# A change to a kernel

A Trainium2 kernel in raw Bass. Each change is traced through the code before it is run; then its result is given, and at the end why.

## The inputs

From the reference program:

~~~python
kernel_name = 'mk_gnn_resnorm_d2_gnn_r8_903ce2'
~~~

The reference program's inputs, by name, type and shape:

~~~text
x: float32 [6250, 128]
src: int32 [106250]
dst: int32 [106250]
edge_attr_4: float32 [106250, 4]
edge_attr_8: float32 [106250, 8]
L0_gnn_w_ih: float32 [512, 128]
L0_gnn_w_hh: float32 [512, 128]
L0_gnn_b_ih: float32 [512]
L0_gnn_b_hh: float32 [512]
L0_gnn_w_lin: float32 [128, 128]
L0_gnn_b_lin: float32 [128]
L1_gnn_W_up_s: float32 [32, 32]
L1_gnn_W_up_v: float32 [32, 32]
L1_gnn_A1: float32 [8, 64]
L1_gnn_b1: float32 [64]
L1_gnn_A2: float32 [64, 64]
L1_gnn_b2: float32 [64]
L1_gnn_A3: float32 [64, 128]
L1_gnn_W_out_s: float32 [64, 32]
L1_gnn_W_out_v: float32 [64, 32]
~~~

## The kernel

This version passes the check below. Parts that the changes do not touch are left out, as marked.

~~~python
from contextlib import ExitStack
import numpy as np
import concourse.bass as bass
from concourse import mybir
F32 = mybir.dt.float32
I32 = mybir.dt.int32
BF16 = mybir.dt.bfloat16
ALU = mybir.AluOpType
ACT = mybir.ActivationFunctionType
P = 128
NODES, DIM, HID = 6250, 128, 128
EDGES = 106250
STEPS = EDGES // NODES
MUL = 32
NODE_TILES = -(-NODES // P)
NODE_COLS = NODE_TILES * P
LAST_ROWS = NODES - (NODE_TILES - 1) * P
CHUNK = 512
CHUNKS = [(c, min(CHUNK, NODE_COLS - c)) for c in range(0, NODE_COLS, CHUNK)]
NCH = len(CHUNKS)
WORK = [(t, c) for t in range(STEPS) for c in range(NCH)]
GATES = (0, 2, 1, 3)
GROUP = 8
HALF = GROUP // 2
SUPER = 64
EDGE_TILES = -(-(-(-EDGES // P)) // SUPER) * SUPER
NGROUP = EDGE_TILES // GROUP
WIN = 80
ROUNDS = -(-NODES // WIN)
TURN = ROUNDS * WIN
FAR = 1 << 24
PAIR = (4, 6, 7)
def window_bases():
    centre = (np.arange(EDGE_TILES) + 0.5) * P * NODES / EDGES
    base = np.clip(np.rint(centre - WIN / 2), 0, None).astype(int)
    width = max(base[g * GROUP + GROUP - 1] - base[g * GROUP] for g in range(NGROUP)) + WIN
    width += width % 2
    base = np.minimum(base, TURN - width)
    return base, width
BASE, GWIDTH = window_bases()
def build(nc, t):
    ctx = ExitStack()
    with ctx:
        def sb(name, shape, dt=F32, scope=ctx):
            return scope.enter_context(nc.sbuf_tensor(name, shape, dt))
        def ps(name, shape, dt=F32, scope=ctx):
            return scope.enter_context(nc.psum_tensor(name, shape, dt))
        def sem(name):
            return ctx.enter_context(nc.semaphore(name))
        x1 = sb("x1", [P, NODE_TILES, DIM])
        dst = sb("dst", [P, EDGE_TILES])
        rel = sb("rel", [P, EDGE_TILES])
        base_row = sb("base_row", [P, EDGE_TILES])
        src_index = sb("src_index", [P, EDGE_TILES], I32)
        attr = sb("attr", [P, 4, EDGE_TILES])
        node_iota = sb("node_iota", [P, WIN])
        ones = sb("ones", [P, P])
        ident = sb("ident", [P, P])
        eps = sb("eps", [P, 1])
# ... lines 60 to 68 left out
        zeros = sb("zeros", [P, 3 * GWIDTH], BF16)
# ... lines 70 to 72 left out
        banks = [ps(f"bank{i}", [P, 512]) for i in range(8)]
        s_const = sem("s_const")
        s_wait = [sem(f"s_gather{i}") for i in range(4)]
        with ExitStack() as scope:
            w_ih = sb("w_ih", [P, 4 * HID], scope=scope)
            w_hh = sb("w_hh", [P, 4 * HID], scope=scope)
            bias2 = sb("bias2", [P, 8], scope=scope)
            bias = sb("bias", [P, 4], scope=scope)
            seq_index = sb("seq_index", [P, NODE_TILES * STEPS], I32, scope=scope)
            dst_int = sb("dst_int", [P, EDGE_TILES], I32, scope=scope)
            inside = sb("inside", [P, EDGE_TILES], scope=scope)
            inside2 = sb("inside2", [P, EDGE_TILES], scope=scope)
            count = sb("count", [P, 1], scope=scope)
            missed = sb("missed", [1, 1], scope=scope)
            hidden = sb("hidden", [P, NODE_COLS], scope=scope)
            cell = sb("cell", [P, NODE_COLS], scope=scope)
            rows = sb("rows", [P, 4, 4, DIM], scope=scope)
            xt = sb("xt", [P, 2, CHUNK], scope=scope)
            act = sb("act", [P, 2, 4, CHUNK], scope=scope)
            tanh_c = sb("tanh_c", [P, 2, CHUNK], scope=scope)
            prod_ig = sb("prod_ig", [P, CHUNK], scope=scope)
            prod_fc = sb("prod_fc", [P, CHUNK], scope=scope)
            s_idx, s_wts, s_rest = sem("s_idx"), sem("s_wts"), sem("s_rest")
            s_turned, s_xt = sem("s_turned"), sem("s_xt")
            s_gate, s_act = sem("s_gate"), sem("s_act")
            s_cell, s_tanh, s_hidden = sem("s_cell"), sem("s_tanh"), sem("s_hidden")
            s_ig, s_fc, s_bias, s_prep = sem("s_ig"), sem("s_fc"), sem("s_bias"), sem("s_prep")
            s_count = sem("s_count")
            s_set = sem("s_set")
            turned_bank = [banks[6], banks[7]]
            gate_bank = banks[:6]
            with nc.Block() as block:
                @block.sync
                def _(sp):
                    sp.dma_start(seq_index[:], t["seq_index"]).then_inc(s_idx, 16)
                    for tile, name in ((ident, "ident"), (w_ih, "w_ih"), (w_hh, "w_hh"), (bias2, "bias2")):
                        sp.dma_start(tile[:], t[name]).then_inc(s_wts, 16)
                    sp.dma_start(dst_int[:], t["dst"]).then_inc(s_const, 16)
                    sp.dma_start(base_row[:], t["base_row"]).then_inc(s_const, 16)
                    sp.dma_start(node_iota[:], t["node_iota"]).then_inc(s_rest, 16)
                    sp.dma_start(x1[:].rearrange("p a d -> p (a d)"), t["x_nodes"]).then_inc(s_rest, 16)
                    sp.dma_start(src_index[:], t["src"]).then_inc(s_rest, 16)
                    sp.dma_start(attr[:].rearrange("p k e -> p (k e)"), t["attr4"]).then_inc(s_rest, 16)
                    for tile, name in ((w_up, "w_up"), (a1, "a1"), (a2, "a2"), (a3, "a3"), (b12, "b12"),
                                       (w_out, "w_out"), (w_lin, "w_lin"), (b_lin, "b_lin")):
                        sp.dma_start(tile[:], t[name]).then_inc(s_rest, 16)
                    sp.wait_ge(s_rest, 16 * 12)
                @block.gpsimd
                def _(pool):
                    pool.memset(ones[:], 1.0).then_inc(s_set, 1)
                    pool.memset(eps[:], 1e-5).then_inc(s_set, 1)
                    pool.memset(zeros[:], 0.0).then_inc(s_set, 1)
                    pool.wait_ge(s_idx, 16)
                    landed = [0] * 4
                    for k, (step, c) in enumerate(WORK):
                        if k >= 4:
                            pool.wait_ge(s_turned, k - 3)
                        c0, width = CHUNKS[c]
                        for j in range(width // P):
                            col = (c0 // P + j) * STEPS + step
                            pool.indirect_dma_start(
                                out=rows[:, k % 4, j, :], out_offset=None, in_=t["x"],
                                in_offset=bass.IndirectOffsetOnAxis(ap=seq_index[:, col:col + 1], axis=0),
                            ).then_inc(s_wait[k % 4], 16)
                @block.tensor
                def _(pe):
                    landed = [0] * 4
                    def turn(k):
                        c0, width = CHUNKS[WORK[k][1]]
                        landed[k % 4] += 16 * (width // P)
                        pe.wait_ge(s_wait[k % 4], landed[k % 4])
                        if k >= 2:
                            pe.wait_ge(s_xt, k - 1)
                        for j in range(width // P):
                            last = pe.transpose(turned_bank[k % 2][:, j * P:(j + 1) * P],
                                                rows[:, k % 4, j, :], ident[:])
                        last.then_inc(s_turned, 1)
                    pe.wait_ge(s_wts, 64)
                    turn(0)
                    for k, (step, c) in enumerate(WORK):
                        if k + 1 < len(WORK):
                            turn(k + 1)
                        c0, width = CHUNKS[c]
                        pe.wait_ge(s_xt, k + 1)
                        for q, gate in enumerate(GATES):
                            n = 4 * k + q
                            if n >= 6:
                                pe.wait_ge(s_act, n - 5)
                            out = gate_bank[n % 6][:, 0:width]
                            last = pe.matmul(out, w_ih[:, gate * HID:(gate + 1) * HID], xt[:, k % 2, 0:width],
                                             start=True, stop=(step == 0))
                            if step:
                                if q == 0:
                                    pe.wait_ge(s_hidden, k - NCH + 1)
                                last = pe.matmul(out, w_hh[:, gate * HID:(gate + 1) * HID],
                                                 hidden[:, c0:c0 + width], start=False, stop=True)
                            last.then_inc(s_gate, 1)
                    pe.wait_ge(s_prep, 5)
                    pe.wait_ge(s_set, 1)
                    pe.matmul(turned_bank[0][0:1, 0:1], count[:], ones[:, 0:1], start=True, stop=True).then_inc(s_count, 1)
                @block.scalar
                def _(act_e):
                    def tanh_cell(k):
                        c0, width = CHUNKS[WORK[k][1]]
                        act_e.wait_ge(s_cell, k + 1)
                        if k >= 2:
                            act_e.wait_ge(s_hidden, k - 1)
                        act_e.activation(tanh_c[:, k % 2, 0:width], cell[:, c0:c0 + width],
                                         ACT.Tanh).then_inc(s_tanh, 1)
                    act_e.wait_ge(s_bias, 1)
                    for k, (step, c) in enumerate(WORK):
                        width = CHUNKS[c][1]
                        for q, gate in enumerate(GATES):
                            n = 4 * k + q
                            if q == 0 and k >= 2:
                                act_e.wait_ge(s_hidden, k - 1)
                            act_e.wait_ge(s_gate, n + 1)
                            act_e.activation(act[:, k % 2, gate, 0:width], gate_bank[n % 6][:, 0:width],
                                             ACT.Tanh if gate == 2 else ACT.Sigmoid,
                                             bias=bias[:, gate:gate + 1]).then_inc(s_act, 1)
                        if k:
                            tanh_cell(k - 1)
                    tanh_cell(len(WORK) - 1)
                @block.vector
                def _(dve):
                    def copy_turned(k):
                        width = CHUNKS[WORK[k][1]][1]
                        dve.wait_ge(s_turned, k + 1)
                        if k >= 2:
                            dve.wait_ge(s_gate, 4 * (k - 1))
                        dve.tensor_copy(xt[:, k % 2, 0:width], turned_bank[k % 2][:, 0:width]).then_inc(s_xt, 1)
                    def new_hidden(k):
                        c0, width = CHUNKS[WORK[k][1]]
                        dve.wait_ge(s_tanh, k + 1)
                        dve.tensor_tensor(hidden[:, c0:c0 + width], act[:, k % 2, 3, 0:width],
                                          tanh_c[:, k % 2, 0:width], ALU.mult).then_inc(s_hidden, 1)
                    dve.wait_ge(s_wts, 64)
                    dve.tensor_tensor(bias[:], bias2[:, 0:4], bias2[:, 4:8], ALU.add).then_inc(s_bias, 1)
                    copy_turned(0)
                    for k, (step, c) in enumerate(WORK):
                        c0, width = CHUNKS[c]
                        if k + 1 < len(WORK):
                            copy_turned(k + 1)
                        if k:
                            new_hidden(k - 1)
                        here = cell[:, c0:c0 + width]
                        gates = act[:, k % 2, :, 0:width]
                        if step == 0:
                            dve.wait_ge(s_act, 4 * k + 2)
                            dve.tensor_tensor(here, gates[:, 0], gates[:, 2], ALU.mult).then_inc(s_cell, 1)
                            dve.wait_ge(s_act, 4 * k + 4)
                            continue
                        n = k - NCH + 1
                        dve.wait_ge(s_act, 4 * k + 2)
                        dve.wait_ge(s_cell, k)
                        dve.tensor_tensor(prod_ig[:, 0:width], gates[:, 0], gates[:, 2], ALU.mult).then_inc(s_ig, 1)
                        dve.wait_ge(s_act, 4 * k + 3)
                        dve.tensor_tensor(prod_fc[:, 0:width], gates[:, 1], here, ALU.mult).then_inc(s_fc, 1)
                        dve.wait_ge(s_ig, n)
                        dve.wait_ge(s_fc, n)
                        dve.tensor_tensor(here, prod_ig[:, 0:width], prod_fc[:, 0:width], ALU.add).then_inc(s_cell, 1)
                        dve.wait_ge(s_act, 4 * k + 4)
                    new_hidden(len(WORK) - 1)
                    dve.wait_ge(s_const, 32)
                    dve.tensor_copy(dst[:], dst_int[:]).then_inc(s_prep, 1)
                    dve.wait_ge(s_prep, 1)
                    dve.tensor_tensor(rel[:], dst[:], base_row[:], ALU.subtract).then_inc(s_prep, 1)
                    dve.wait_ge(s_prep, 2)
                    dve.tensor_scalar(inside[:], rel[:], 0.0, None, ALU.is_ge).then_inc(s_prep, 1)
                    dve.wait_ge(s_prep, 3)
                    dve.scalar_tensor_tensor(inside2[:], rel[:], float(WIN), inside[:], ALU.is_lt,
                                             ALU.mult).then_inc(s_prep, 1)
                    dve.wait_ge(s_prep, 4)
                    dve.tensor_reduce(count[:], inside2[:], mybir.AxisListType.X, ALU.add).then_inc(s_prep, 1)
                    dve.wait_ge(s_count, 1)
                    dve.tensor_scalar(missed[:], turned_bank[0][0:1, 0:1], float(EDGES), float(ROUNDS - 1),
                                      ALU.is_lt, ALU.mult).then_inc(s_prep, 1)
                    dve.wait_ge(s_prep, 6)
                    dve.tensor_scalar(rounds_word[:], missed[:], 1.0, None, ALU.add).then_inc(s_prep, 1)
                    dve.wait_ge(s_prep, 7)
            x1t = sb("x1t", [P, 2, P], scope=scope)
            up = sb("up", [P, 4, P], scope=scope)
# ... lines 255 to 258 left out
            with nc.Block() as block:
                @block.tensor
                def _(pe):
                    for n in range(NODE_TILES):
                        if n >= 4:
                            pe.wait_ge(s_sum, n - 3)
                        out = banks[n % 4][:, 0:P]
                        pe.matmul(out, hidden[:, n * P:(n + 1) * P], w_lin[:], start=True, stop=False)
                        pe.matmul(out, ones[0:1, :], b_lin[:], start=False, stop=True).then_inc(s_po, 1)
                    for n in range(NODE_TILES):
                        pe.wait_ge(s_norm, n + 1)
                        if n >= 2:
                            pe.wait_ge(s_x1c, n - 1)
                        pe.transpose(banks[4 + n % 2][:, 0:P], x1[:, n, :], ident[:]).then_inc(s_x1t, 1)
                        pe.wait_ge(s_x1c, n + 1)
                        if n >= 2:
                            pe.wait_ge(s_up, n - 1)
                        pe.matmul(banks[6 + n % 2][:, 0:P], x1t[:, n % 2, :], w_up[:],
                                  start=True, stop=True).then_inc(s_upp, 1)
                @block.vector
                def _(dve):
                    for n in range(NODE_TILES):
                        dve.wait_ge(s_po, n + 1)
                        dve.tensor_tensor(x1[:, n, :], banks[n % 4][:, 0:P], x1[:, n, :], ALU.add).then_inc(s_sum, 1)
                        dve.wait_ge(s_sum, n + 1)
                        dve.bn_stats(stats[:, n, :], x1[:, n, :]).then_inc(s_st, 1)
                        dve.wait_ge(s_st, n + 1)
                        dve.bn_aggr(moments[:, n, :], stats[:, n, :]).then_inc(s_mom, 1)
                    dve.wait_ge(s_sqrt, 1)
                    dve.reciprocal(rstd[:], rstd[:]).then_inc(s_rstd, 1)
                    dve.wait_ge(s_rstd, 1)
                    for n in range(NODE_TILES):
                        dve.tensor_scalar(x1[:, n, :], x1[:, n, :], moments[:, n, 0:1], rstd[:, n:n + 1],
                                          ALU.subtract, ALU.mult).then_inc(s_norm, 1)
# ... lines 293 to 299 left out
                def _(act_e):
                    act_e.wait_ge(s_mom, NODE_TILES)
                    act_e.activation(rstd[:], moments[:, :, 1], ACT.Sqrt, bias=eps[:]).then_inc(s_sqrt, 1)
                    for n in range(NODE_TILES):
                        act_e.wait_ge(s_x1t, n + 1)
                        if n >= 2:
                            act_e.wait_ge(s_upp, n - 1)
                        act_e.activation(x1t[:, n % 2, :], banks[4 + n % 2][:, 0:P], ACT.Copy).then_inc(s_x1c, 1)
                        if n:
                            projected(act_e, n - 1)
                    projected(act_e, NODE_TILES - 1)
                @block.sync
                def _(sp):
                    for n in range(NODE_TILES):
                        sp.wait_ge(s_up, n + 1)
                        sp.dma_start(t["table"][n * P:(n + 1) * P, :], up[:, n % 4, :]).then_inc(s_table[n % 4], 16)
                    for i in range(4):
                        sp.wait_ge(s_table[i], 16 * len(range(i, NODE_TILES, 4)))
        acc = sb("acc", [P, 3, TURN])
        feats = sb("feats", [P, 2, 512])
        h1 = sb("h1", [P, 2, 512])
        h2 = sb("h2", [P, 2, 512])
        sender = sb("sender", [P, 4, HALF, P])
        msg = sb("msg", [P, 2, HALF, 9, MUL])
        select = sb("select", [P, 2, HALF, 4, WIN])
        wrap = sb("wrap", [P, EDGE_TILES])
        e_rel, e_zero, e_turn = sem("e_rel"), sem("e_zero"), sem("e_turn")
        e_feats = [sem("e_feats0"), sem("e_feats1")]
        e_gather = [sem(f"e_gather{i}") for i in range(4)]
        e_p1, e_h1, e_p2, e_h2, e_w = (sem(n) for n in ("e_p1", "e_h1", "e_p2", "e_h2", "e_w"))
        e_sel, e_msg, e_half, e_group, e_acc = (sem(n) for n in ("e_sel", "e_msg", "e_half", "e_group", "e_acc"))
        e_sems = [e_rel, e_zero, e_turn, *e_feats, *e_gather, e_p1, e_h1, e_p2, e_h2, e_w,
                  e_sel, e_msg, e_half, e_group, e_acc]
        p1_bank, p2_bank = banks[0], banks[1]
        weight_bank, acc_bank = banks[2:5], banks[5:7]
        NHALF = 2 * NGROUP
        with nc.Block() as block:
            @block.gpsimd
            def _(pool):
                pool.memset(acc[:].rearrange("p a b -> p (a b)"), 0.0).then_inc(e_zero, 1)
                pool.wait_ge(e_zero, 1)
                pool.sem_clear(e_zero)
        rounds = nc.values_load(rounds_word[0:1, 0:1], min_val=1, max_val=ROUNDS)
        with nc.Fori(0, rounds):
            with nc.Block() as block:
                @block.sync
                def _(sp):
                    for s in range(EDGE_TILES // SUPER):
                        if s >= 2:
                            sp.wait_ge(e_p1, GROUP * (s - 1))
                        sp.dma_start(feats[:, s % 2, :], t["attr8"][s]).then_inc(e_feats[s % 2], 16)
                @block.gpsimd
                def _(pool):
                    for hg in range(NHALF):
                        if hg >= 4:
                            pool.wait_ge(e_msg, hg - 3)
                        for j in range(HALF):
                            tile = hg * HALF + j
                            pool.indirect_dma_start(
                                out=sender[:, hg % 4, j, :], out_offset=None, in_=t["table"],
                                in_offset=bass.IndirectOffsetOnAxis(ap=src_index[:, tile:tile + 1], axis=0),
                            ).then_inc(e_gather[hg % 4], 16)
                @block.tensor
                def _(pe):
# ... lines 364 to 394 left out
                    def sum_receivers(hg):
                        g, half = divmod(hg, 2)
                        bank = acc_bank[g % 2]
                        if half == 0:
                            if g >= 2:
                                pe.wait_ge(e_acc, g - 1)
                            pe.matmul(bank[:, 0:3 * GWIDTH], zeros[:, 0:P], zeros[:], start=True, stop=False,
                                      skip_group_check=True)
                        pe.wait_ge(e_sel, hg + 1)
                        pe.wait_ge(e_msg, hg + 1)
                        for j in range(HALF):
                            tile = hg * HALF + j
                            off = int(BASE[tile] - BASE[g * GROUP])
# ... lines 408 to 431 left out
                def _(act_e):
                    def silu1(g):
                        if g >= NGROUP:
                            return
                        act_e.wait_ge(e_p1, g + 1)
                        if g >= 2:
                            act_e.wait_ge(e_p2, g - 1)
                        act_e.activation(h1[:, g % 2, :], p1_bank[:], ACT.Silu, bias=b12[:, 0:1]).then_inc(e_h1, 1)
                    def silu2(g):
                        if g >= NGROUP:
                            return
                        act_e.wait_ge(e_p2, g + 1)
                        if g >= 2:
                            act_e.wait_ge(e_w, 2 * (g - 1))
                        act_e.activation(h2[:, g % 2, :], p2_bank[:], ACT.Silu, bias=b12[:, 1:2]).then_inc(e_h2, 1)
                    silu1(0)
                    for g in range(NGROUP):
                        silu1(g + 1)
                        silu2(g)
                @block.vector
                def _(dve):
                    dve.tensor_tensor(rel[:], dst[:], base_row[:], ALU.subtract).then_inc(e_rel, 1)
                    dve.wait_ge(e_rel, 1)
                    def selections(hg):
                        if hg >= NHALF:
                            return
                        if hg >= 2:
                            dve.wait_ge(e_half, hg - 1)
                        for j in range(HALF):
                            tile = hg * HALF + j
                            for k in range(4):
                                last = dve.tensor_scalar(select[:, hg % 2, j, k, :], node_iota[:],
                                                         rel[:, tile:tile + 1], attr[:, k, tile:tile + 1],
                                                         ALU.is_equal, ALU.mult)
                        last.then_inc(e_sel, 1)
                    def messages(hg):
                        dve.wait_ge(e_w, hg + 1)
                        dve.wait_ge(e_gather[hg % 4], 16 * HALF * (hg // 4 + 1))
                        m = msg[:, hg % 2]
                        w = weight_bank[hg % 3][:].rearrange("p (j v u) -> p j v u", j=HALF, v=4)
                        row = sender[:, hg % 4].rearrange("p j (k u) -> p j k u", k=4)
                        dve.tensor_tensor(m[:, :, 0, :], row[:, :, 0, :], w[:, :, 0, :], ALU.mult)
                        dve.tensor_tensor(m[:, :, 5:8:2, :], row[:, :, 0:1, :].to_broadcast([P, HALF, 2, MUL]),
                                          w[:, :, 1:2, :].to_broadcast([P, HALF, 2, MUL]), ALU.mult)
                        dve.tensor_tensor(m[:, :, 1:4, :], row[:, :, 1:4, :],
                                          w[:, :, 2:3, :].to_broadcast([P, HALF, 3, MUL]), ALU.mult)
                        last = dve.tensor_tensor(m[:, :, 4:9:2, :], row[:, :, 1:4, :],
                                                 w[:, :, 3:4, :].to_broadcast([P, HALF, 3, MUL]), ALU.mult)
                        last.then_inc(e_msg, 1)
# ... lines 481 to 499 left out
                    dve.wait_ge(e_rel, 2)
                    dve.tensor_scalar(wrap[:], dst[:], 0.0, float(TURN), ALU.is_lt, ALU.mult).then_inc(e_rel, 1)
                    dve.wait_ge(e_rel, 3)
                    dve.tensor_tensor(dst[:], dst[:], wrap[:], ALU.add).then_inc(e_rel, 1)
                    dve.wait_ge(e_rel, 4)
            with nc.Block() as block:
                @block.sync
                def _(sp):
                    turned = t["turned"].rearrange("(p a) n -> p a n", p=P)
                    with sp.If(rounds > 1):
                        sp.dma_start(turned, acc[:]).then_inc(e_turn, 16)
                        sp.wait_ge(e_turn, 16)
                        sp.dma_start(acc[:, :, 0:TURN - WIN], turned[:, :, WIN:TURN]).then_inc(e_turn, 16)
                        sp.dma_start(acc[:, :, TURN - WIN:TURN], turned[:, :, 0:WIN]).then_inc(e_turn, 16)
                        sp.wait_ge(e_turn, 48)
            with nc.Block() as block:
                @block.gpsimd
                def _(pool):
                    with pool.If(rounds > 1):
                        pool.dma_reset(range(e_gather[0].num, e_gather[3].num + 1))
                        for s in e_sems:
                            pool.sem_clear(s)
        f_po, f_sum, f_mom, f_sqrt, f_rstd, f_norm, f_st, f_out, f_w = (sem(n) for n in (
            "f_po", "f_sum", "f_mom", "f_sqrt", "f_rstd", "f_norm", "f_st", "f_out", "f_w"))
        scale = float(1 / np.sqrt(np.float32(2 * MUL))) / 10.0
        with nc.Block() as block:
            @block.tensor
            def _(pe):
                pe.wait_ge(f_w, 3)
                for n in range(NODE_TILES):
                    if n >= 4:
                        pe.wait_ge(f_sum, 2 * (n - 3))
                    out, c0 = banks[n % 4], n * P
                    c1 = min(c0 + P, TURN)
                    pe.matmul(out[:, 0:P], acc[:, 0, c0:c1], w_out[:, 0:P], start=True, stop=False)
                    pe.matmul(out[:, 0:P], acc[:, 1, c0:c1], w_out[:, P:2 * P], start=False, stop=False)
                    pe.matmul(out[:, 0:P], acc[0:64, 2, c0:c1], w_out[0:64, 2 * P:3 * P],
                              start=False, stop=True).then_inc(f_po, 1)
            @block.vector
            def _(dve):
                for row, col in ((0, P), (64, P), (MUL, 2 * P)):
                    view = w_out[row:row + MUL, col:col + P]
                    dve.tensor_scalar(view, view, float(1 / np.sqrt(np.float32(3))), None, ALU.mult).then_inc(f_w, 1)
                for n in range(NODE_TILES):
                    dve.wait_ge(f_po, n + 1)
                    out = banks[n % 4]
                    dve.scalar_tensor_tensor(x1[:, n, 0:MUL], out[:, 0:MUL], scale, x1[:, n, 0:MUL],
                                             ALU.mult, ALU.add).then_inc(f_sum, 1)
                    dve.scalar_tensor_tensor(x1[:, n, MUL:].rearrange("p (u i) -> p u i", i=3),
                                             out[:, MUL:P].rearrange("p (i u) -> p u i", i=3), scale,
                                             x1[:, n, MUL:].rearrange("p (u i) -> p u i", i=3),
                                             ALU.mult, ALU.add).then_inc(f_sum, 1)
                    dve.wait_ge(f_sum, 2 * n + 2)
                    dve.bn_stats(stats[:, n, :], x1[:, n, :]).then_inc(f_st, 1)
                    dve.wait_ge(f_st, n + 1)
                    dve.bn_aggr(moments[:, n, :], stats[:, n, :]).then_inc(f_mom, 1)
                dve.wait_ge(f_sqrt, 1)
                dve.reciprocal(rstd[:], rstd[:]).then_inc(f_rstd, 1)
                dve.wait_ge(f_rstd, 1)
                for n in range(NODE_TILES):
                    dve.tensor_scalar(x1[:, n, :], x1[:, n, :], moments[:, n, 0:1], rstd[:, n:n + 1],
                                      ALU.subtract, ALU.mult).then_inc(f_norm, 1)
            @block.scalar
            def _(act_e):
                act_e.wait_ge(f_mom, NODE_TILES)
                act_e.activation(rstd[:], moments[:, :, 1], ACT.Sqrt, bias=eps[:]).then_inc(f_sqrt, 1)
            @block.sync
            def _(sp):
                step, full = 12, NODE_TILES - 1
                for n in range(0, full, step):
                    sp.wait_ge(f_norm, n + step)
                    sp.dma_start(t["out"][n * P:(n + step) * P, :].rearrange("(a p) d -> p a d", p=P),
                                 x1[:, n:n + step, :]).then_inc(f_out, 16)
                sp.wait_ge(f_norm, NODE_TILES)
                sp.dma_start(t["out"][full * P:NODES, :], x1[0:LAST_ROWS, full, :]).then_inc(f_out, 16)
                sp.wait_ge(f_out, 16 * (full // step + 1))
def lay_out(i):
    a = {}
    a["x"] = i["x"]
    pad = NODE_COLS - NODES
    a["x_nodes"] = np.pad(i["x"], ((0, pad), (0, 0))).reshape(NODE_TILES, P, DIM).transpose(1, 0, 2)
    a["x_nodes"] = a["x_nodes"].reshape(P, NODE_TILES * DIM)
# ... lines 582 to 590 left out
                  .transpose(0, 1, 2, 5, 3, 4).reshape(EDGE_TILES // SUPER, P, HALF * P))
    a["w_ih"] = i["L0_gnn_w_ih"].T
    a["w_hh"] = i["L0_gnn_w_hh"].T
    a["bias2"] = np.concatenate([i["L0_gnn_b_ih"].reshape(4, HID).T, i["L0_gnn_b_hh"].reshape(4, HID).T], axis=1)
    a["w_lin"] = i["L0_gnn_w_lin"].T
    a["b_lin"] = i["L0_gnn_b_lin"].reshape(1, HID)
    up = np.zeros((P, P), np.float32)
# ... lines 598 to 616 left out
        cols = slice(MUL * (k + 1), MUL * (k + 2))
# ... lines 618 to 626 left out
def kernel(**inputs):
# ... lines 628 to 631 left out
    t = {k: nc.dram_tensor(k + "_in", v.shape, mybir.dt.from_np(v.dtype), kind="ExternalInput").ap()
         for k, v in arrays.items()}
    t["table"] = nc.dram_tensor("table", (NODE_COLS, P), F32, kind="Internal").ap()
    t["turned"] = nc.dram_tensor("turned", (3 * P, TURN), F32, kind="Internal").ap()
    t["out"] = nc.dram_tensor("out", (NODES, DIM), F32, kind="ExternalOutput").ap()
    build(nc, t)
    result = run_bass_kernel_spmd(nc, [{k + "_in": v for k, v in arrays.items()}], core_ids=[0])
    return result.results[0]["out"]
~~~

## The check

Each version is built for the chip and then run in the instruction-level simulator with its race detector on. The run must end, and the outputs must be finite and agree with the reference within bounds. A version can fail by a data race, a semaphore race, a deadlock, NaN or inf, wrong values, a read of memory that it has not written, or a refusal by the build. The simulator fills memory that was never written with NaN and refuses most reads of bytes that still belong to an earlier tile.

## Change 1, to the kernel above

~~~diff
--- before.py
+++ after.py
@@ -29,6 +29,7 @@
 ROUNDS = -(-NODES // WIN)
 TURN = ROUNDS * WIN
 FAR = 1 << 24
+DVE_FACTORS = 2
 PAIR = (4, 6, 7)
 def window_bases():
     centre = (np.arange(EDGE_TILES) + 0.5) * P * NODES / EDGES
@@ -76,8 +77,7 @@
         with ExitStack() as scope:
             w_ih = sb("w_ih", [P, 4 * HID], scope=scope)
             w_hh = sb("w_hh", [P, 4 * HID], scope=scope)
-            bias2 = sb("bias2", [P, 8], scope=scope)
-            bias = sb("bias", [P, 4], scope=scope)
+            bias2 = sb("bias2", [P, 2, 4 * HID], scope=scope)
             seq_index = sb("seq_index", [P, NODE_TILES * STEPS], I32, scope=scope)
             dst_int = sb("dst_int", [P, EDGE_TILES], I32, scope=scope)
             inside = sb("inside", [P, EDGE_TILES], scope=scope)
@@ -85,28 +85,68 @@
             count = sb("count", [P, 1], scope=scope)
             missed = sb("missed", [1, 1], scope=scope)
             hidden = sb("hidden", [P, NODE_COLS], scope=scope)
+            x_t = hidden
             cell = sb("cell", [P, NODE_COLS], scope=scope)
-            rows = sb("rows", [P, 4, 4, DIM], scope=scope)
-            xt = sb("xt", [P, 2, CHUNK], scope=scope)
+            rows = sb("rows", [P, 4, 4, 4 * HID], scope=scope)
             act = sb("act", [P, 2, 4, CHUNK], scope=scope)
             tanh_c = sb("tanh_c", [P, 2, CHUNK], scope=scope)
             prod_ig = sb("prod_ig", [P, CHUNK], scope=scope)
             prod_fc = sb("prod_fc", [P, CHUNK], scope=scope)
-            s_idx, s_wts, s_rest = sem("s_idx"), sem("s_wts"), sem("s_rest")
-            s_turned, s_xt = sem("s_turned"), sem("s_xt")
-            s_gate, s_act = sem("s_gate"), sem("s_act")
+            s_wts, s_idx, s_rest = sem("s_wts"), sem("s_idx"), sem("s_rest")
+            s_xt = [sem(f"s_xt{i}") for i in range(4)]
+            s_in, s_row, s_sumb, s_set = sem("s_in"), sem("s_row"), sem("s_sumb"), sem("s_set")
+            s_store = [sem(f"s_store{i}") for i in range(4)]
+            s_turned, s_gate, s_act = sem("s_turned"), sem("s_gate"), sem("s_act")
             s_cell, s_tanh, s_hidden = sem("s_cell"), sem("s_tanh"), sem("s_hidden")
-            s_ig, s_fc, s_bias, s_prep = sem("s_ig"), sem("s_fc"), sem("s_bias"), sem("s_prep")
-            s_count = sem("s_count")
-            s_set = sem("s_set")
-            turned_bank = [banks[6], banks[7]]
-            gate_bank = banks[:6]
+            s_ig, s_fc, s_prep, s_count = sem("s_ig"), sem("s_fc"), sem("s_prep"), sem("s_count")
+            xt_parts = np.array_split(np.arange(NODE_TILES), 4)
+            in_rows = rows[:].rearrange("p a b n -> p (a b) n")
             with nc.Block() as block:
                 @block.sync
                 def _(sp):
-                    sp.dma_start(seq_index[:], t["seq_index"]).then_inc(s_idx, 16)
-                    for tile, name in ((ident, "ident"), (w_ih, "w_ih"), (w_hh, "w_hh"), (bias2, "bias2")):
-                        sp.dma_start(tile[:], t[name]).then_inc(s_wts, 16)
+                    for tile, name in ((w_ih, "w_ih"), (bias2, "bias2")):
+                        view = tile[:] if tile is w_ih else tile[:].rearrange("p a n -> p (a n)")
+                        sp.dma_start(view, t[name]).then_inc(s_wts, 16)
+                    for i, part in enumerate(xt_parts):
+                        cols = slice(int(part[0]) * P, int(part[-1] + 1) * P)
+                        sp.dma_start(x_t[:, cols], t["x_t"][:, cols]).then_inc(s_xt[i], 16)
+                    for tile, name in ((w_hh, "w_hh"), (ident, "ident"), (seq_index, "seq_index")):
+                        sp.dma_start(tile[:], t[name]).then_inc(s_idx, 16)
+                    for n in range(NODE_TILES):
+                        sp.wait_ge(s_row, n + 1)
+                        sp.dma_start(t["gates"][n * P:(n + 1) * P, :], in_rows[:, n % 16, :]).then_inc(s_store[n % 4], 16)
+                    for i in range(4):
+                        sp.wait_ge(s_store[i], 16 * len(range(i, NODE_TILES, 4)))
+                @block.gpsimd
+                def _(pool):
+                    pool.memset(ones[:], 1.0)
+                    pool.memset(eps[:], 1e-5)
+                    pool.memset(zeros[:], 0.0).then_inc(s_set, 1)
+                    pool.wait_ge(s_set, 1)
+                @block.tensor
+                def _(pe):
+                    pe.wait_ge(s_wts, 32)
+                    for i, part in enumerate(xt_parts):
+                        pe.wait_ge(s_xt[i], 16)
+                        for n in map(int, part):
+                            if n >= 8:
+                                pe.wait_ge(s_row, n - 7)
+                            pe.matmul(banks[n % 8][:], x_t[:, n * P:(n + 1) * P], w_ih[:],
+                                      start=True, stop=True).then_inc(s_in, 1)
+                @block.vector
+                def _(dve):
+                    dve.wait_ge(s_wts, 32)
+                    dve.tensor_tensor(bias2[:, 0, :], bias2[:, 0, :], bias2[:, 1, :], ALU.add).then_inc(s_sumb, 1)
+                    dve.wait_ge(s_sumb, 1)
+                    for n in range(NODE_TILES):
+                        dve.wait_ge(s_in, n + 1)
+                        if n >= 16:
+                            dve.wait_ge(s_store[n % 4], 16 * ((n - 16) // 4 + 1))
+                        dve.tensor_tensor(in_rows[:, n % 16, :], banks[n % 8][:], bias2[:, 0, :],
+                                          ALU.add).then_inc(s_row, 1)
+            with nc.Block() as block:
+                @block.sync
+                def _(sp):
                     sp.dma_start(dst_int[:], t["dst"]).then_inc(s_const, 16)
                     sp.dma_start(base_row[:], t["base_row"]).then_inc(s_const, 16)
                     sp.dma_start(node_iota[:], t["node_iota"]).then_inc(s_rest, 16)
@@ -119,11 +159,7 @@
                     sp.wait_ge(s_rest, 16 * 12)
                 @block.gpsimd
                 def _(pool):
-                    pool.memset(ones[:], 1.0).then_inc(s_set, 1)
-                    pool.memset(eps[:], 1e-5).then_inc(s_set, 1)
-                    pool.memset(zeros[:], 0.0).then_inc(s_set, 1)
-                    pool.wait_ge(s_idx, 16)
-                    landed = [0] * 4
+                    pool.wait_ge(s_idx, 48)
                     for k, (step, c) in enumerate(WORK):
                         if k >= 4:
                             pool.wait_ge(s_turned, k - 3)
@@ -131,45 +167,40 @@
                         for j in range(width // P):
                             col = (c0 // P + j) * STEPS + step
                             pool.indirect_dma_start(
-                                out=rows[:, k % 4, j, :], out_offset=None, in_=t["x"],
+                                out=rows[:, k % 4, j, :], out_offset=None, in_=t["gates"],
                                 in_offset=bass.IndirectOffsetOnAxis(ap=seq_index[:, col:col + 1], axis=0),
                             ).then_inc(s_wait[k % 4], 16)
                 @block.tensor
                 def _(pe):
                     landed = [0] * 4
-                    def turn(k):
-                        c0, width = CHUNKS[WORK[k][1]]
+                    pe.wait_ge(s_idx, 48)
+                    for k, (step, c) in enumerate(WORK):
+                        c0, width = CHUNKS[c]
                         landed[k % 4] += 16 * (width // P)
                         pe.wait_ge(s_wait[k % 4], landed[k % 4])
-                        if k >= 2:
-                            pe.wait_ge(s_xt, k - 1)
-                        for j in range(width // P):
-                            last = pe.transpose(turned_bank[k % 2][:, j * P:(j + 1) * P],
-                                                rows[:, k % 4, j, :], ident[:])
-                        last.then_inc(s_turned, 1)
-                    pe.wait_ge(s_wts, 64)
-                    turn(0)
-                    for k, (step, c) in enumerate(WORK):
-                        if k + 1 < len(WORK):
-                            turn(k + 1)
-                        c0, width = CHUNKS[c]
-                        pe.wait_ge(s_xt, k + 1)
                         for q, gate in enumerate(GATES):
                             n = 4 * k + q
-                            if n >= 6:
-                                pe.wait_ge(s_act, n - 5)
-                            out = gate_bank[n % 6][:, 0:width]
-                            last = pe.matmul(out, w_ih[:, gate * HID:(gate + 1) * HID], xt[:, k % 2, 0:width],
-                                             start=True, stop=(step == 0))
+                            if n >= 8:
+                                pe.wait_ge(s_act, n - 7)
+                            bank, cols = banks[n % 8], slice(gate * HID, (gate + 1) * HID)
+                            for j in range(width // P):
+                                last = pe.matmul(bank[:, j * P:(j + 1) * P], rows[:, k % 4, j, cols], ident[:],
+                                                 is_transpose=True, start=(j == 0), stop=False,
+                                                 skip_group_check=True)
+                            if q == 3:
+                                last.then_inc(s_turned, 1)
+                            if step and q == 0:
+                                pe.wait_ge(s_hidden, k - NCH + 1)
                             if step:
-                                if q == 0:
-                                    pe.wait_ge(s_hidden, k - NCH + 1)
-                                last = pe.matmul(out, w_hh[:, gate * HID:(gate + 1) * HID],
-                                                 hidden[:, c0:c0 + width], start=False, stop=True)
-                            last.then_inc(s_gate, 1)
+                                last = pe.matmul(bank[:, 0:width], w_hh[:, cols], hidden[:, c0:c0 + width],
+                                                 start=False, stop=True, skip_group_check=True)
+                                last.then_inc(s_gate, 1)
+                            elif q < 3:
+                                last.then_inc(s_gate, 1)
+                            else:
+                                pe.nop().then_inc(s_gate, 1)
                     pe.wait_ge(s_prep, 5)
-                    pe.wait_ge(s_set, 1)
-                    pe.matmul(turned_bank[0][0:1, 0:1], count[:], ones[:, 0:1], start=True, stop=True).then_inc(s_count, 1)
+                    pe.matmul(banks[0][0:1, 0:1], count[:], ones[:, 0:1], start=True, stop=True).then_inc(s_count, 1)
                 @block.scalar
                 def _(act_e):
                     def tanh_cell(k):
@@ -179,7 +210,6 @@
                             act_e.wait_ge(s_hidden, k - 1)
                         act_e.activation(tanh_c[:, k % 2, 0:width], cell[:, c0:c0 + width],
                                          ACT.Tanh).then_inc(s_tanh, 1)
-                    act_e.wait_ge(s_bias, 1)
                     for k, (step, c) in enumerate(WORK):
                         width = CHUNKS[c][1]
                         for q, gate in enumerate(GATES):
@@ -187,43 +217,30 @@
                             if q == 0 and k >= 2:
                                 act_e.wait_ge(s_hidden, k - 1)
                             act_e.wait_ge(s_gate, n + 1)
-                            act_e.activation(act[:, k % 2, gate, 0:width], gate_bank[n % 6][:, 0:width],
-                                             ACT.Tanh if gate == 2 else ACT.Sigmoid,
-                                             bias=bias[:, gate:gate + 1]).then_inc(s_act, 1)
+                            act_e.activation(act[:, k % 2, gate, 0:width], banks[n % 8][:, 0:width],
+                                             ACT.Tanh if gate == 2 else ACT.Sigmoid).then_inc(s_act, 1)
                         if k:
                             tanh_cell(k - 1)
                     tanh_cell(len(WORK) - 1)
                 @block.vector
                 def _(dve):
-                    def copy_turned(k):
-                        width = CHUNKS[WORK[k][1]][1]
-                        dve.wait_ge(s_turned, k + 1)
-                        if k >= 2:
-                            dve.wait_ge(s_gate, 4 * (k - 1))
-                        dve.tensor_copy(xt[:, k % 2, 0:width], turned_bank[k % 2][:, 0:width]).then_inc(s_xt, 1)
                     def new_hidden(k):
                         c0, width = CHUNKS[WORK[k][1]]
                         dve.wait_ge(s_tanh, k + 1)
                         dve.tensor_tensor(hidden[:, c0:c0 + width], act[:, k % 2, 3, 0:width],
                                           tanh_c[:, k % 2, 0:width], ALU.mult).then_inc(s_hidden, 1)
-                    dve.wait_ge(s_wts, 64)
-                    dve.tensor_tensor(bias[:], bias2[:, 0:4], bias2[:, 4:8], ALU.add).then_inc(s_bias, 1)
-                    copy_turned(0)
                     for k, (step, c) in enumerate(WORK):
                         c0, width = CHUNKS[c]
-                        if k + 1 < len(WORK):
-                            copy_turned(k + 1)
                         if k:
                             new_hidden(k - 1)
                         here = cell[:, c0:c0 + width]
                         gates = act[:, k % 2, :, 0:width]
+                        dve.wait_ge(s_act, 4 * k + 2)
                         if step == 0:
-                            dve.wait_ge(s_act, 4 * k + 2)
                             dve.tensor_tensor(here, gates[:, 0], gates[:, 2], ALU.mult).then_inc(s_cell, 1)
                             dve.wait_ge(s_act, 4 * k + 4)
                             continue
                         n = k - NCH + 1
-                        dve.wait_ge(s_act, 4 * k + 2)
                         dve.wait_ge(s_cell, k)
                         dve.tensor_tensor(prod_ig[:, 0:width], gates[:, 0], gates[:, 2], ALU.mult).then_inc(s_ig, 1)
                         dve.wait_ge(s_act, 4 * k + 3)
@@ -245,7 +262,7 @@
                     dve.wait_ge(s_prep, 4)
                     dve.tensor_reduce(count[:], inside2[:], mybir.AxisListType.X, ALU.add).then_inc(s_prep, 1)
                     dve.wait_ge(s_count, 1)
-                    dve.tensor_scalar(missed[:], turned_bank[0][0:1, 0:1], float(EDGES), float(ROUNDS - 1),
+                    dve.tensor_scalar(missed[:], banks[0][0:1, 0:1], float(EDGES), float(ROUNDS - 1),
                                       ALU.is_lt, ALU.mult).then_inc(s_prep, 1)
                     dve.wait_ge(s_prep, 6)
                     dve.tensor_scalar(rounds_word[:], missed[:], 1.0, None, ALU.add).then_inc(s_prep, 1)
@@ -315,21 +332,23 @@
                         sp.dma_start(t["table"][n * P:(n + 1) * P, :], up[:, n % 4, :]).then_inc(s_table[n % 4], 16)
                     for i in range(4):
                         sp.wait_ge(s_table[i], 16 * len(range(i, NODE_TILES, 4)))
-        acc = sb("acc", [P, 3, TURN])
+        acc = sb("acc", [P, 3, max(TURN, NODE_COLS)])
         feats = sb("feats", [P, 2, 512])
         h1 = sb("h1", [P, 2, 512])
         h2 = sb("h2", [P, 2, 512])
         sender = sb("sender", [P, 4, HALF, P])
         msg = sb("msg", [P, 2, HALF, 9, MUL])
         select = sb("select", [P, 2, HALF, 4, WIN])
+        match = sb("match", [P, 2, HALF, WIN])
         wrap = sb("wrap", [P, EDGE_TILES])
         e_rel, e_zero, e_turn = sem("e_rel"), sem("e_zero"), sem("e_turn")
         e_feats = [sem("e_feats0"), sem("e_feats1")]
         e_gather = [sem(f"e_gather{i}") for i in range(4)]
         e_p1, e_h1, e_p2, e_h2, e_w = (sem(n) for n in ("e_p1", "e_h1", "e_p2", "e_h2", "e_w"))
-        e_sel, e_msg, e_half, e_group, e_acc = (sem(n) for n in ("e_sel", "e_msg", "e_half", "e_group", "e_acc"))
+        e_match, e_sel, e_sel2, e_msg, e_half, e_group, e_acc = (
+            sem(n) for n in ("e_match", "e_sel", "e_sel2", "e_msg", "e_half", "e_group", "e_acc"))
         e_sems = [e_rel, e_zero, e_turn, *e_feats, *e_gather, e_p1, e_h1, e_p2, e_h2, e_w,
-                  e_sel, e_msg, e_half, e_group, e_acc]
+                  e_match, e_sel, e_sel2, e_msg, e_half, e_group, e_acc]
         p1_bank, p2_bank = banks[0], banks[1]
         weight_bank, acc_bank = banks[2:5], banks[5:7]
         NHALF = 2 * NGROUP
@@ -401,6 +420,7 @@
                             pe.matmul(bank[:, 0:3 * GWIDTH], zeros[:, 0:P], zeros[:], start=True, stop=False,
                                       skip_group_check=True)
                         pe.wait_ge(e_sel, hg + 1)
+                        pe.wait_ge(e_sel2, hg + 1)
                         pe.wait_ge(e_msg, hg + 1)
                         for j in range(HALF):
                             tile = hg * HALF + j
@@ -444,10 +464,26 @@
                         if g >= 2:
                             act_e.wait_ge(e_w, 2 * (g - 1))
                         act_e.activation(h2[:, g % 2, :], p2_bank[:], ACT.Silu, bias=b12[:, 1:2]).then_inc(e_h2, 1)
-                    silu1(0)
+                    def selections(hg):
+                        act_e.wait_ge(e_match, hg + 1)
+                        if hg >= 2:
+                            act_e.wait_ge(e_half, hg - 1)
+                        for j in range(HALF):
+                            tile = hg * HALF + j
+                            for k in range(DVE_FACTORS, 4):
+                                last = act_e.activation(select[:, hg % 2, j, k, :], match[:, hg % 2, j], ACT.Copy,
+                                                        scale=attr[:, k, tile:tile + 1])
+                        last.then_inc(e_sel2, 1)
+                    for g in range(2):
+                        silu1(g)
+                    silu2(0)
+                    silu1(2)
+                    silu2(1)
                     for g in range(NGROUP):
-                        silu1(g + 1)
-                        silu2(g)
+                        selections(2 * g)
+                        silu1(g + 3)
+                        selections(2 * g + 1)
+                        silu2(g + 2)
                 @block.vector
                 def _(dve):
                     dve.tensor_tensor(rel[:], dst[:], base_row[:], ALU.subtract).then_inc(e_rel, 1)
@@ -457,12 +493,17 @@
                             return
                         if hg >= 2:
                             dve.wait_ge(e_half, hg - 1)
-                        for j in range(HALF):
-                            tile = hg * HALF + j
-                            for k in range(4):
-                                last = dve.tensor_scalar(select[:, hg % 2, j, k, :], node_iota[:],
-                                                         rel[:, tile:tile + 1], attr[:, k, tile:tile + 1],
-                                                         ALU.is_equal, ALU.mult)
+                            dve.wait_ge(e_sel2, hg - 1)
+                        tiles = slice(hg * HALF, hg * HALF + HALF)
+                        full = [P, HALF, WIN]
+                        dve.tensor_tensor(match[:, hg % 2], node_iota[:].rearrange("p (a n) -> p a n", a=1).to_broadcast(full),
+                                          rel[:, tiles].rearrange("p (j n) -> p j n", n=1).to_broadcast(full),
+                                          ALU.is_equal).then_inc(e_match, 1)
+                        dve.wait_ge(e_match, hg + 1)
+                        for k in range(DVE_FACTORS):
+                            last = dve.tensor_tensor(
+                                select[:, hg % 2, :, k, :], match[:, hg % 2],
+                                attr[:, k, tiles].rearrange("p (j n) -> p j n", n=1).to_broadcast(full), ALU.mult)
                         last.then_inc(e_sel, 1)
                     def messages(hg):
                         dve.wait_ge(e_w, hg + 1)
@@ -507,7 +548,7 @@
                 def _(sp):
                     turned = t["turned"].rearrange("(p a) n -> p a n", p=P)
                     with sp.If(rounds > 1):
-                        sp.dma_start(turned, acc[:]).then_inc(e_turn, 16)
+                        sp.dma_start(turned, acc[:, :, 0:TURN]).then_inc(e_turn, 16)
                         sp.wait_ge(e_turn, 16)
                         sp.dma_start(acc[:, :, 0:TURN - WIN], turned[:, :, WIN:TURN]).then_inc(e_turn, 16)
                         sp.dma_start(acc[:, :, TURN - WIN:TURN], turned[:, :, 0:WIN]).then_inc(e_turn, 16)
@@ -529,8 +570,7 @@
                 for n in range(NODE_TILES):
                     if n >= 4:
                         pe.wait_ge(f_sum, 2 * (n - 3))
-                    out, c0 = banks[n % 4], n * P
-                    c1 = min(c0 + P, TURN)
+                    out, c0, c1 = banks[n % 4], n * P, n * P + P
                     pe.matmul(out[:, 0:P], acc[:, 0, c0:c1], w_out[:, 0:P], start=True, stop=False)
                     pe.matmul(out[:, 0:P], acc[:, 1, c0:c1], w_out[:, P:2 * P], start=False, stop=False)
                     pe.matmul(out[:, 0:P], acc[0:64, 2, c0:c1], w_out[0:64, 2 * P:3 * P],
@@ -565,7 +605,8 @@
                 act_e.activation(rstd[:], moments[:, :, 1], ACT.Sqrt, bias=eps[:]).then_inc(f_sqrt, 1)
             @block.sync
             def _(sp):
-                step, full = 12, NODE_TILES - 1
+                full = NODE_TILES - 1
+                step = min(12, full)
                 for n in range(0, full, step):
                     sp.wait_ge(f_norm, n + step)
                     sp.dma_start(t["out"][n * P:(n + step) * P, :].rearrange("(a p) d -> p a d", p=P),
@@ -575,7 +616,6 @@
                 sp.wait_ge(f_out, 16 * (full // step + 1))
 def lay_out(i):
     a = {}
-    a["x"] = i["x"]
     pad = NODE_COLS - NODES
     a["x_nodes"] = np.pad(i["x"], ((0, pad), (0, 0))).reshape(NODE_TILES, P, DIM).transpose(1, 0, 2)
     a["x_nodes"] = a["x_nodes"].reshape(P, NODE_TILES * DIM)
@@ -591,7 +631,8 @@
                   .transpose(0, 1, 2, 5, 3, 4).reshape(EDGE_TILES // SUPER, P, HALF * P))
     a["w_ih"] = i["L0_gnn_w_ih"].T
     a["w_hh"] = i["L0_gnn_w_hh"].T
-    a["bias2"] = np.concatenate([i["L0_gnn_b_ih"].reshape(4, HID).T, i["L0_gnn_b_hh"].reshape(4, HID).T], axis=1)
+    a["x_t"] = np.pad(i["x"].T, ((0, 0), (0, pad)))
+    a["bias2"] = np.broadcast_to(np.concatenate([i["L0_gnn_b_ih"], i["L0_gnn_b_hh"]]), (P, 8 * HID))
     a["w_lin"] = i["L0_gnn_w_lin"].T
     a["b_lin"] = i["L0_gnn_b_lin"].reshape(1, HID)
     up = np.zeros((P, P), np.float32)
@@ -632,6 +673,7 @@
     t = {k: nc.dram_tensor(k + "_in", v.shape, mybir.dt.from_np(v.dtype), kind="ExternalInput").ap()
          for k, v in arrays.items()}
     t["table"] = nc.dram_tensor("table", (NODE_COLS, P), F32, kind="Internal").ap()
+    t["gates"] = nc.dram_tensor("gates", (NODE_COLS, 4 * HID), F32, kind="Internal").ap()
     t["turned"] = nc.dram_tensor("turned", (3 * P, TURN), F32, kind="Internal").ap()
     t["out"] = nc.dram_tensor("out", (NODES, DIM), F32, kind="ExternalOutput").ap()
     build(nc, t)
~~~

### Trace

1. Diff in order.
 - `DVE_FACTORS = 2` is a new constant.
 - `bias2` becomes [P,2,512]; `bias` and `xt` go; `x_t = hidden` is an alias; `rows` becomes [P,4,4,512], viewed as `in_rows` [P,16,512]. Semaphores `s_xt[4]`, `s_in`, `s_row`, `s_sumb` and `s_store[4]` are new; `s_bias` goes.
 - A new first block computes x·w_ih + bias in banks 0 to 7 and stores it to DRAM `gates`.
 - The LSTM block gathers `gates`, transposes into `banks[n % 8]`, adds w_hh·hidden, and uses `pe.nop()` for one `s_gate` increment. ACT drops its bias; DVE drops `copy_turned`.
 - The count matmul and its reader move to `banks[0]`.
 - The edge phase adds `match`, `e_match` and `e_sel2`; ACT makes factors 2 and 3 of `select`; the silu order changes. `acc` takes width max(TURN, NODE_COLS).
 - The final loop drops the clip at TURN; the output step is min(12, 48). `lay_out` adds `x_t` and the wide `bias2`; DRAM `gates` is added.

2. Space. NODES 6250 gives NODE_TILES 49, NODE_COLS 6272, EDGE_TILES 832. The scope's large tiles are `rows` 32768, `hidden` and `cell` 25088 each, `act` 16384, `bias2` 4096, `w_ih`/`w_hh` 4096, index and prep tiles about 13.3 KB, `tanh_c` and products 8192: about 129 KB. Persistent `x1`, `attr` and the edge tables are about 52 KB, plus small tiles. That is well below about 208 KiB. In the edge phase `acc` stays 3·6320·4 = 75840 bytes and `match` adds 2560. Space is no concern.

3. Block 1 inputs. `s_wts` receives two increments of 16, and both PE and DVE wait for 32. Each `s_xt[i]` receives one DMA, waited at 16 before that part of `x_t` is read. `w_hh`, `ident` and `seq_index` raise `s_idx` to 48, which Pool and PE await in the next block. The alias `x_t = hidden` is first overwritten by `new_hidden` in the next block, after DVE consumed every `s_in`. These reads are covered.

4. Block 1 banks. Matmul n writes `banks[n % 8]`, [128,512] fp32, exactly one bank. At n=8 PE waits `s_row` ≥ 1, so DVE has read bank 0; at n=48 it waits for 41, so tile 40 is read. DVE waits `s_in` ≥ n+1. DVE takes one PSUM input and one SBUF input, which is legal. `s_sumb` covers the bias sum before it is reread. This handshake holds.

5. Block 1 stores. Is slot n % 16 free when DVE rewrites it?
 - SP runs `sp.wait_ge(s_row, n + 1)`, then the DMA from `in_rows[:, n % 16, :]` with `.then_inc(s_store[n % 4], 16)`. Nothing makes store n wait for store n−4.
 - DVE fills n = 0 to 15 with no store wait, so stores 0 to 15 can all be issued. `s_store[0]` then has stores 0, 4, 8 and 12 in flight.
 - At n=16 DVE runs `dve.wait_ge(s_store[0], 16)`, meant to show that store 0 has finished reading slot 0.
 - The Trainium skill's DMA page says that an increment of 16 is made of +1s from engines finishing independently, that completion is not FIFO per issuing engine, and that two in-flight DMAs sharing a semaphore can fill each other's count; it asks for one semaphore per in-flight slot.
 - So 16 can be met by parts of stores 0, 4, 8 and 12. At n=17 `s_store[1]` has the same mix of 1, 5, 9 and 13. At n=32 the wait is 80 on `s_store[0]`, meant for stores 0 to 16, with 20, 24 and 28 possibly in flight. At n=48 it is 144, with stores up to 44 sharing.
 - The final loop waits for full totals (13·16 for i=0) and is sound, but comes after the rewrites.
 This is a wait that different increments can meet, followed by a write to a slot a store may still read.

6. By contrast, other streams: `rows[k % 4]` gathers use `s_wait[k % 4]`, and Pool waits `s_turned` ≥ k−3 before reusing slot and semaphore. PE waits for the full sum of all gathers issued there. In the first four trips 64 each arrives (width 512); the last chunk has width 128 and one gather. Only one batch per semaphore is open, so the fault of step 5 does not recur here.

7. LSTM banks. At n ≥ 8 PE waits `s_act` ≥ n−7, so the same bank's reader has finished. Transposes use `start=(j == 0)`, clearing the bank's bits once; later j overwrite clear bits. fp32 transposes set the bits, according to the PSUM page, so the w_hh matmul with `start=False` adds. `hidden` is awaited at k−12 (NCH 13) before q=0. The sums come out as intended.

8. The nop. At step 0, q=3, `last.then_inc(s_turned, 1)` is on the transpose, and `pe.nop().then_inc(s_gate, 1)` signals ACT. For k=0, ACT waits `s_gate` ≥ 4 and reads `banks[3]`. Does the nop imply that the transposes finished? The PSUM page says that an increment on a trailing nop is not a completion signal, since the sequencer waits only for dispatch. No ACT wait on `s_turned` exists. ACT's read of bank 3 is therefore unordered with PE's writes, for all 13 chunks of step 0: a second fault, a bank race, later than block 1.

9. LSTM DVE and ACT. `act` slot k % 2 is protected by `s_hidden` ≥ k−1; `cell` by `s_cell` and by `new_hidden(k-1)`, which awaits `s_tanh`. The count matmul uses `banks[0]`; the last ACT read of it precedes `s_act` waits that DVE makes before raising `s_prep` to 5, so PE is behind it. `ones` was set in block 1 and Pool waited `s_set`. No further hole.

10. Edge phase. `match` slot hg % 2 is rewritten after `e_sel2` ≥ hg−1, so ACT finished half hg−2; DVE's own readers of that slot lie behind `e_half` ≥ hg−1, because PE awaits `e_sel`. `select` is rewritten on both engines only after `e_half`. PE waits `e_sel`, `e_sel2` and `e_msg`. The new semaphores are in `e_sems`. ACT now runs silus up to group 2 before `selections(0)`, while PE's issue order is in the lines left out; whether that order can keep up with this lookahead is not decided here.

11. Tail. Last c1 = 48·128+128 = 6272 ≤ 6320, so the removed clip is harmless. min(12, 48) = 12 leaves the output DMA unchanged. The turn copy names columns 0 to TURN, matching `turned`.

12. Weighing. The `s_store` wait stands in the first block and is ambiguous from its first use at n=16, with four stores able to share the semaphore. The nop bank race comes afterwards, and the silu order remains open. The forecast is a semaphore race on `s_store`, with a data race as the next likeliest report.

Verdict before the run: it fails with a semaphore race (chance of passing: 17 in 100).

### Result

The version failed with a semaphore race.

~~~text
SemaphoreRace: DVE (I-305) waits for semaphore $116 s_store0 >= 16, which can be met by SP (I-62) (incremented it to 16) and also by SP (I-86) (incremented it to 64): on hardware the wait may pass after either.
~~~

## Trying a fix

Step 5 found this fault. At n=16 DVE (I-305) needs `s_store0` at 16 from store 0, but stores 4, 8 and 12 are also open; SP (I-62) brings 16, SP (I-86) 64. Ordering SP's stores within each of the four semaphores mends every such wait.

~~~diff
--- before.py
+++ after.py
@@ -115,4 +115,6 @@
                     for n in range(NODE_TILES):
                         sp.wait_ge(s_row, n + 1)
+                        if n >= 4:
+                            sp.wait_ge(s_store[n % 4], 16 * (n // 4))
                         sp.dma_start(t["gates"][n * P:(n + 1) * P, :], in_rows[:, n % 16, :]).then_inc(s_store[n % 4], 16)
                     for i in range(4):
~~~

Store n now starts only after store n-4 has landed, so every increment above DVE's target comes after those it counts. At n=16 only store 0 can bring 16; at n=48 the target 144 counts stores 0 to 32. SP never waits for a store not yet issued, so no cycle forms. Space and totals are unchanged. The main risk is the `pe.nop()` signal of step 8 or the silu order against left-out PE lines. Chance of passing: 72 in 100.

The patched version failed with a semaphore race.

~~~text
SemaphoreRace: Activation (I-8689) waits for semaphore $121 s_gate >= 1, which can be met by PE (I-3206) (incremented it to 1) and also by PE (I-3219) (incremented it to 4): on hardware the wait may pass after either.
~~~

### A second try, on top of the first

The `s_store` race is gone; the fault of step 8, which it hid, now shows, and wider. Activation (I-8689) waits for `s_gate` >= 1, at k=0, q=0. PE (I-3206) takes the count to 1; PE (I-3219) takes it to 4, which for k=0 is `pe.nop().then_inc(s_gate, 1)`. The nop waits for no transpose to complete, so its increment may arrive before those of gates q=0 to 2, and every step-0 wait is ambiguous. An extra `s_turned` wait by ACT at q=3 would leave these open. The change added the nop because the last transpose already raises `s_turned`, which only Pool awaits. Every `s_gate` increment must come only after the PE operations that it stands for have completed. Pool can instead await `s_gate` at 4(k-3), the count after batch k-4, which frees that transpose's increment for `s_gate`.

~~~diff
--- before.py
+++ after.py
@@ -97,5 +97,5 @@
             s_in, s_row, s_sumb, s_set = sem("s_in"), sem("s_row"), sem("s_sumb"), sem("s_set")
             s_store = [sem(f"s_store{i}") for i in range(4)]
-            s_turned, s_gate, s_act = sem("s_turned"), sem("s_gate"), sem("s_act")
+            s_gate, s_act = sem("s_gate"), sem("s_act")
             s_cell, s_tanh, s_hidden = sem("s_cell"), sem("s_tanh"), sem("s_hidden")
             s_ig, s_fc, s_prep, s_count = sem("s_ig"), sem("s_fc"), sem("s_prep"), sem("s_count")
@@ -165,5 +165,5 @@
                     for k, (step, c) in enumerate(WORK):
                         if k >= 4:
-                            pool.wait_ge(s_turned, k - 3)
+                            pool.wait_ge(s_gate, 4 * (k - 3))
                         c0, width = CHUNKS[c]
                         for j in range(width // P):
@@ -190,6 +190,4 @@
                                                  is_transpose=True, start=(j == 0), stop=False,
                                                  skip_group_check=True)
-                            if q == 3:
-                                last.then_inc(s_turned, 1)
                             if step and q == 0:
                                 pe.wait_ge(s_hidden, k - NCH + 1)
@@ -197,9 +195,5 @@
                                 last = pe.matmul(bank[:, 0:width], w_hh[:, cols], hidden[:, c0:c0 + width],
                                                  start=False, stop=True, skip_group_check=True)
-                                last.then_inc(s_gate, 1)
-                            elif q < 3:
-                                last.then_inc(s_gate, 1)
-                            else:
-                                pe.nop().then_inc(s_gate, 1)
+                            last.then_inc(s_gate, 1)
                     pe.wait_ge(s_prep, 5)
                     pe.matmul(banks[0][0:1, 0:1], count[:], ones[:, 0:1], start=True, stop=True).then_inc(s_count, 1)
~~~

All four increments per k now sit on matmuls or transposes, which complete in order. At k=4 Pool needs 4, reached after the last read of batch 0's `rows`; the general count 4(k-3) matches. Later slots wait also for the w_hh matmul, but that depends on no newer gather, so no cycle forms. The open risk is a second fault in the edge phase, where the silu lookahead meets left-out PE lines. Chance of passing: 80 in 100.

The patched version passed the check.

The run confirms that both races are gone and that the silu order fits the left-out PE lines in the simulator; the version was not run on a chip. Both patches cure. SP keeps at most one store open per semaphore, and at steps after 0 Pool waits also for the q=3 w_hh matmul. Try 2's "every step-0 wait is ambiguous" is too wide: at k=12, q=3 no later nop can stand in, though that wait still does not show that the q=3 transposes have finished.

## Why change 1 failed

Two rules decide the case.

The first is on the Trainium skill's DMA page: completion is not FIFO per issuing engine, and in-flight DMAs that share a semaphore can fill each other's count. Before the change this fault was not there: there was no `gates` store, because the kernel gathered `x` itself.

The second is on the Trainium skill's PSUM page: the sequencer handles a trailing nop once earlier instructions are dispatched, not completed, so its increment says nothing about them. It can also be counted in place of an earlier gate's increment, which makes this a semaphore race as well as an early read of a bank. Before the change every `s_gate` increment sat on a matmul, and `s_turned` had a transpose of its own.

A chip could be harmed by either: DVE may overwrite a slot that a store still reads, sending wrong rows to `gates`, and ACT may read a gate bank that PE is still writing (neither was run).

The trace in hindsight. The forecast was right, and step 5 decided it.

Step 8 found the nop but read it too narrowly, as a bank race at q=3 alone. The second run reported it as a semaphore race on the wait for q=0: the early increment also spoils the counts of the gates before it. Step 8 also has a false detail: it puts the unordered read in bank 3 for all 13 chunks, but `banks[n % 8]` with n = 4k+3 is bank 3 for even k and bank 7 for odd k.

Step 10 left the silu lookahead open because PE's order is left out, and its `e_half` argument also leans on unprinted lines. The patched version alters neither, and its passing run settles both for the simulator only.

To carry over. When a change adds a ring of DMAs, count how many DMAs on one semaphore can be in flight at the wait that frees a slot. If more than one can, and the later ones are not held back until those that the total counts have landed, an intermediate total does not identify the finished DMA. Count a nop's increment in the same way: unless its engine has first waited for them or drained, it can arrive ahead of the increments of the matmuls or transposes issued before it.
